# A change to a kernel

A Trainium2 kernel in raw Bass. Each change is traced through the code before it is run; then its result is given, and at the end why.

## The inputs

From the reference program:

~~~python
kernel_name = 'mk_xattn_ffn_d1_seqx_r2_e8ff2b'
~~~

The reference program's inputs, by name, type and shape:

~~~text
x: float32 [2, 2048, 512]
ctx_768: float32 [2, 77, 384]
L0_xattn_Wq: float32 [512, 1024]
L0_xattn_Wk: float32 [384, 1024]
L0_xattn_Wv: float32 [384, 1024]
L0_xattn_Wout: float32 [1024, 512]
L0_xattn_bout: float32 [512]
L0_ffn_W_r: float32 [512, 512]
L0_ffn_W_k: float32 [512, 512]
L0_ffn_W_v: float32 [512, 512]
L0_ffn_mu_r: float32 [512]
L0_ffn_mu_k: float32 [512]
~~~

## The kernel

This version passes the check below. Parts that the changes do not touch are left out, as marked.

~~~python
from contextlib import ExitStack
import concourse.bass as bass
from concourse import mybir
F32 = mybir.dt.float32
F32R = mybir.dt.float32r
ALU = mybir.AluOpType
ACT = mybir.ActivationFunctionType
X = mybir.AxisListType.X
P = 128
Q = 32
HEADS = 8
STRETCH = 1.5
EPS = 1e-5
BANK = 512
def xattn_ffn(nc, x, ctx_768, Wq, Wk, Wv, Wout, bout, W_r, W_k, W_v, mu_r, mu_k, out):
    batches, seq, D = x.shape
    C = ctx_768.shape[2]
    J = ctx_768.shape[0] * ctx_768.shape[1]
    inner = Wq.shape[1]
    DH = inner // HEADS
    assert DH == P and D == 4 * P and C % P == 0 and P < J < 2 * P
    DC = D // P
    CC = C // P
    TILES = batches * seq // P
    GROUP = 4
    GROUPS = TILES // GROUP
    GROUPS_PER_BATCH = seq // P // GROUP
    HPB = BANK // J
    HEAD_BANKS = [(b, min(b + HPB, HEADS)) for b in range(0, HEADS, HPB)]
    assert len(HEAD_BANKS) == 3 and GROUPS_PER_BATCH == 4
    SCALE = float(DH) ** -0.5
    HJ = HEADS * J
    QK = 2 * J
    FULL = QK // Q
    REST = QK - FULL * Q
    BLOCKS = FULL + 2
    WIDE = BLOCKS * Q
# ... lines 38 to 40 left out
    HIGH_ROWS = ONE1 + 1 - (FULL + 1) * Q
    SPLIT = J // Q
    FIRST = J - SPLIT * Q
    assert 0 < FIRST < Q and Q - REST < REST
    P_GROUPS = [(0, 4), (4, 8), (8, BLOCKS)]
    EARLY = HEAD_BANKS[1][1]
# ... lines 47 to 50 left out
    x_dram = nc.dram_tensor("x_rows", (TILES * P, D), F32, kind="Internal").ap()
    p_dram = nc.dram_tensor("prob_rows", (TILES * P, 4 * WIDE), F32, kind="Internal").ap()
    act_dram = nc.dram_tensor("square_rows", (TILES * P, D), F32, kind="Internal").ap()
    x2_dram = nc.dram_tensor("x2_rows", (TILES * P, D), F32, kind="Internal").ap()
    with ExitStack() as stack:
        base = -(-nc.sbuf_base // 64) * 64
        cursor = [base]
        def size_of(shape):
            n = 4
            for s in shape[1:]:
                n *= s
            return -(-n // 32) * 32
        def sb(name, shape, dt=F32, at=None):
            offset = cursor[0] if at is None else at
            if at is None:
                cursor[0] += size_of(shape)
            assert offset + size_of(shape) <= nc.sbuf_top, (name, offset, size_of(shape), nc.sbuf_top)
            return nc.alloc_sbuf_tensor_at(name, shape, dt, offset=offset)
# ... lines 69 to 81 left out
        normed = sb("normed", [P, D])
        normed2 = sb("normed2", [P, D])
        handed = sb("handed", [P, D])
        xT_hi = sb("xT_hi", [P, DC, P], F32R)
        at_xT = cursor[0]
        xT = sb("xT", [P, DC, P])
        xT_lo = sb("xT_lo", [P, DC, P], F32R, at=at_xT)
# ... lines 89 to 100 left out
        mixed, mixed_hi, mixed_lo = {}, {}, {}
# ... lines 102 to 107 left out
        act_handed = sb("act_handed", [P, D])
        at_actT = cursor[0]
        actT = sb("actT", [P, DC, P])
        act_lo = sb("act_lo", [P, DC, P], F32R, at=at_actT)
        act_hi = sb("act_hi", [P, DC, P], F32R)
# ... lines 113 to 116 left out
        xn2T = sb("xn2T", [P, DC, P + 1])
# ... lines 118 to 166 left out
        def bank(name):
            return stack.enter_context(nc.psum_tensor(name, [P, BANK], F32))
        S = [bank(f"scores{i}") for i in range(3)]
        T = [bank(f"ffn{i}") for i in range(3)]
        O = bank("attended")
        XB = bank("spare")
        def sem(name):
            return stack.enter_context(nc.semaphore(name))
# ... lines 175 to 201 left out
        xn_stored, xn_handed = sem("xn_stored"), sem("xn_handed")
        x_turned, xT_hi_ready, xT_ready = sem("x_turned"), sem("xT_hi_ready"), sem("xT_ready")
# ... lines 204 to 213 left out
        xn2_stored, xn2_handed, xn2T_ready = sem("xn2_stored"), sem("xn2_handed"), sem("xn2T_ready")
# ... lines 215 to 220 left out
        act_stored, act_landed, act_turned, act_hi_ready, act_split = (
            sem("act_stored"), sem("act_landed"), sem("act_turned"), sem("act_hi_ready"), sem("act_split"))
# ... lines 223 to 226 left out
        def begun(n):
            return not isinstance(n, int) or n >= 0
        def is_tile(t):
            return not isinstance(t, int) or 0 <= t < TILES
        def turned_by_pe(t):
            return isinstance(t, int) and t < 2
        def is_last(t):
            return isinstance(t, int) and t == TILES - 1
        def place(g, s):
            return 4 * g + s
        def comes_in_steps(t):
            return is_tile(t) and not (isinstance(t, int) and t < 6)
        def turns(eng, step):
            with eng.Fori(1, GROUPS - 1) as g:
                for s in range(GROUP):
                    step(g, s)
            for s in range(GROUP):
                step(GROUPS - 1, s)
            step(GROUPS, 0)
        def x_view(rows):
            return rows[:].rearrange("p (c k) -> p c k", k=P)
        def in_quarters(rows):
            return rows[:].rearrange("p (c q i) -> p c q i", q=4, i=Q)
        def by_quarter(rows):
            return rows[:].rearrange("p (q c i) -> p c q i", q=4, i=Q)
        def head_columns(h):
            return h // 2, slice((h % 2) * J, (h % 2 + 1) * J)
        def score_banks(t):
            return T if isinstance(t, int) and t == 1 else S
        WQ_BANKS = T + [XB]
        A_BANKS = [S, T]
        V_BANKS = [XB, T[0], T[1]]
        B_BANKS = [S[0], S[1], S[2], XB]
        LAST_BANKS = [XB, S[2]]
        block = stack.enter_context(nc.Block())
        @block.sync
        def _(sp):
            wq_rows = Wq.rearrange("(c p) n -> p c n", p=P)
            def load_rows(dst, src, loaded):
                sp.dma_start(dst[:], src.rearrange("(c p) n -> p c n", p=P)).then_inc(loaded, 16)
            def load_x_in(i):
                sp.dma_start(x_in[i][:], xt[i * P:(i + 1) * P, :]).then_inc(x_loaded[i], 16)
# ... lines 269 to 279 left out
            def load_quarters(w, src):
                rows = src.rearrange("(b i) (q k) -> q i b k", i=Q, q=4)
                for q in range(4):
                    sp.dma_start(raw_w[w][q * Q:(q + 1) * Q, :, :], rows[q]).then_inc(ffn_loaded[w], 16)
# ... lines 284 to 288 left out
            def load_bias():
                sp.wait_ge(bias_cleared, 1)
                bias = bout.rearrange("(a d) -> a d", a=1)
                for row in (ONE1 % Q, ONE2 % Q):
                    sp.dma_start(bias_rows[row:row + 1, :], bias).then_inc(bias_loaded, 16)
            def store_x(t):
                sp.wait_ge(xn_ready, t + 1)
                sp.dma_start(x_dram[bass.ds(t * P, P), :], normed[:]).then_inc(xn_stored, 16)
            def hand(dram, t, landed, to=handed):
                rows = dram[bass.ds(t * P, P), :].rearrange("(r i) (q k) -> q i r k", i=Q, q=4)
                for q in range(4):
                    sp.dma_start(to[q * Q:(q + 1) * Q, :].rearrange("i (r k) -> i r k", r=4), rows[q]
                                 ).then_inc(landed, 16)
            def hand_x(t):
                sp.wait_ge(xn_stored, 16 * (t - 1))
                if begun(t - 5):
                    sp.wait_ge(xn2T_ready, 1 if isinstance(t, int) and t == 5 else t - 3)
                elif begun(t - 3):
                    sp.wait_ge(x_turned, t)
                hand(x_dram, t, xn_handed)
            def store_probs(t):
                sp.wait_ge(probs_ready, t + 1)
                sp.dma_start(p_dram[bass.ds(t * P, P), :], probs[:].rearrange("p q k -> p (q k)")
                             ).then_inc(probs_stored, 16)
            def hand_probs(t):
                sp.wait_ge(probs_stored, 16 * (t + 1))
                if begun(t - 1):
                    sp.wait_ge(probs_turned, t)
                rows = p_dram[bass.ds(t * P, P), :].rearrange("(r i) (q k) -> q i r k", i=Q, q=4)
                for q in range(4):
                    sp.dma_start(probs_handed[q * Q:(q + 1) * Q, :, :], rows[q]).then_inc(probs_landed, 16)
            def store_x2(t):
                sp.wait_ge(xn2_ready, t + 1)
                sp.dma_start(x2_dram[bass.ds(t * P, P), :], normed2[:]).then_inc(xn2_stored, 16)
            def hand_x2(t):
                sp.wait_ge(xn2_stored, 16 * (t + 1))
                if not begun(t - 3):
                    sp.wait_ge(x_turned, 5 if t == 0 else 6)
                    if begun(t - 2):
                        sp.wait_ge(xn2T_ready, t)
                elif is_tile(t + 3):
                    sp.wait_ge(x_turned, t + 4)
                else:
                    sp.wait_ge(xn2T_ready, t)
                hand(x2_dram, t, xn2_handed)
            def store_squares(t):
                sp.wait_ge(square_ready, t + 1)
                sp.dma_start(act_dram[bass.ds(t * P, P), :], act[:]).then_inc(act_stored, 16)
            def hand_squares(t):
                sp.wait_ge(act_stored, 16 * (t + 1))
                if begun(t - 1):
                    sp.wait_ge(act_turned, t)
                hand(act_dram, t, act_landed, act_handed)
            def load_x(t, slot):
                sp.wait_ge(x2_ready, t - 3)
                sp.dma_start(x_in[slot][:], xt[bass.ds(t * P, P), :]).then_inc(x_loaded[slot], 16)
            def store(t, slot):
                sp.wait_ge(out_ready, t + 1)
                sp.dma_start(yt[bass.ds(t * P, P), :], x2[slot][:]).then_inc(stored[slot], 16)
            def store_last():
                rows = yt[(TILES - 1) * P:TILES * P, :]
                for i in range(2):
                    cols = slice(i * D // 2, (i + 1) * D // 2)
                    sp.wait_ge(last_ready, i + 1)
                    sp.dma_start(rows[:, cols], x2[3][:, cols]).then_inc(stored[3], 16)
            def step(g, s):
                t = place(g, s)
                if comes_in_steps(t + 3):
                    store_x(t + 3)
                store(t - 3, (s + 1) % 4)
                if comes_in_steps(t + 3):
                    hand_x(t + 3)
                if is_tile(t + 4):
                    load_x(t + 4, s)
                if is_tile(t + 2):
                    store_probs(t + 2)
                if is_tile(t - 1) and not is_last(t - 1):
                    store_squares(t - 1)
                if is_tile(t) and not is_last(t):
                    store_x2(t)
                if is_tile(t - 1) and not is_last(t - 1):
                    hand_squares(t - 1)
                if is_tile(t) and not is_last(t):
                    hand_x2(t)
                if is_tile(t + 2):
                    hand_probs(t + 2)
            load_bias()
            store_x(2)
            hand_x(2)
# ... lines 378 to 396 left out
            hand_x2(0)
            store_x(5)
            load_x(4, 0)
            store_probs(3)
            load_x(5, 1)
            hand_x(5)
            store_x2(1)
            hand_probs(3)
            hand_x2(1)
            load_x(6, 2)
            store_probs(4)
            store_squares(0)
            store_x2(2)
            hand_probs(4)
            hand_squares(0)
            hand_x2(2)
            store_x(6)
            store_squares(1)
            hand_x(6)
            hand_squares(1)
            store_probs(5)
            load_x(7, 3)
            hand_probs(5)
            store_x2(3)
            store(0, 0)
            hand_x2(3)
# ... lines 423 to 430 left out
        def _(te):
            def three_passes(psum, left, right, first, last):
                te.matmul(psum, left[0], right[0], start=first, stop=False)
                te.matmul(psum, left[0], right[1], start=False, stop=False)
                return te.matmul(psum, left[1], right[0], start=False, stop=last)
            def turn_x(t):
                te.wait_ge(xn_ready, t + 1)
                if begun(t - 1):
                    te.wait_ge(xT_ready, t)
                rows = normed2 if t else normed
                for c in range(DC):
                    last = te.transpose(O[:, c * P:(c + 1) * P], rows[:, c * P:(c + 1) * P], identity[:])
                last.then_inc(x_turned, 1)
            def scores(t):
                te.wait_ge(xT_ready, t + 1)
# ... lines 446 to 480 left out
            def ffn_rows(bank, parts, weights, meanwhile=None):
                for c in range(DC):
                    rows = tuple(p[:, c, :] for p in parts)
                    last = three_passes(bank[:], rows, tuple(w[:, c, :] for w in weights), c == 0, c == DC - 1)
                    if c == 0 and meanwhile:
                        meanwhile()
                return last
            def key_rows(t):
                if begun(t - 1):
                    te.wait_ge(relu_ready, t)
                else:
                    te.wait_ge(W_ready, DC)
                te.wait_ge(mixed_split["k"], t + 1)
                ffn_rows(T[1], (mixed_hi["k"], mixed_lo["k"]), WT["k"]).then_inc(k_done, 1)
            def gate_rows(t, meanwhile=None):
                if begun(t - 1):
                    te.wait_ge(gate_ready, t)
                else:
                    te.wait_ge(W_ready, 2 * DC)
                te.wait_ge(mixed_split["r"], t + 1)
                ffn_rows(T[0], (mixed_hi["r"], mixed_lo["r"]), WT["r"], meanwhile).then_inc(r_done, 1)
            def value_rows(t):
                if begun(t - 1):
                    te.wait_ge(gated, t)
                else:
                    te.wait_ge(W_ready, 3 * DC)
                te.wait_ge(act_split, t + 1)
                ffn_rows(T[2], (act_hi, act_lo), WT["v"]).then_inc(kv_done, 1)
            def turn_last_x2():
                te.wait_ge(xn2_ready, TILES)
                te.wait_ge(exp_done, 3 * TILES)
                for c in range(DC):
                    last = te.transpose(S[0][:, c * P:(c + 1) * P], normed2[:, c * P:(c + 1) * P], identity[:])
                last.then_inc(last_turned, 1)
            def turn_last_squares():
                te.wait_ge(square_ready, TILES)
                for c in range(DC):
                    last = te.transpose(S[1][:, c * P:(c + 1) * P], normed[:, c * P:(c + 1) * P], identity[:])
                last.then_inc(act_turned, 1)
            def last_value_rows():
                te.wait_ge(act_split, TILES)
                for i, bank in enumerate(LAST_BANKS):
                    cols = slice(i * D // 2, (i + 1) * D // 2)
                    for c in range(DC):
                        last = three_passes(bank[:, 0:D // 2], (act_hi[:, c, :], act_lo[:, c, :]),
                                            tuple(w[:, c, cols] for w in WT["v"]), c == 0, c == DC - 1)
                    last.then_inc(last_done, 1)
            def step(g, s):
                t = place(g, s)
                if is_tile(t + 2):
                    scores(t + 2)
                if is_tile(t):
                    attend(t)
                if is_last(t):
                    value_rows(t - 3)
                key_rows(t - 1)
                gate_rows(t - 1, turn_last_x2 if is_last(t) else None)
                if is_last(t - 1):
                    turn_last_squares()
                if not is_last(t + 1):
                    value_rows(t - 2)
                if is_last(t - 1):
                    last_value_rows()
# ... lines 544 to 565 left out
            def keep_busy(n):
                for _ in range(n):
                    te.matmul(T[0][:, 0:P], normed[:, 0:P], normed[:, 0:P], start=True, stop=True)
# ... lines 569 to 651 left out
        def _(act_e):
            copy = nc.scalar.copy
            def x_norm(t, slot):
                act_e.wait_ge(shift1_ready, t + 1)
                if begun(t - 3):
                    act_e.wait_ge(xn_stored, 16 * (t - 2))
                elif begun(t - 2):
                    act_e.wait_ge(x_turned, 1)
                to = x_view((normed, normed2)[t]) if turned_by_pe(t) else by_quarter(normed)
                rows = x_in[slot] if slot is not None else x_early[t - 4]
                rows = x_view(rows) if turned_by_pe(t) else in_quarters(rows)
                nc.scalar.activation(to, rows, ACT.Identity, bias=shift1[:], scale=rstd1[:]).then_inc(xn_ready, 1)
            def x2_norm(t, slot):
                act_e.wait_ge(shift2_ready, t + 1)
                if begun(t - 1):
                    act_e.wait_ge(xn2_stored, 16 * t)
                else:
                    act_e.wait_ge(x_turned, 2)
                to = in_quarters(normed2) if is_last(t) else normed2[:]
                rows = by_quarter(x2[slot]) if is_last(t) else x2[slot][:]
                nc.scalar.activation(to, rows, ACT.Identity, bias=shift2[:], scale=rstd2[:]).then_inc(xn2_ready, 1)
            def x_hi(t):
                act_e.wait_ge(x_turned, t + 1)
                if begun(t - 2):
                    act_e.wait_ge(scores_done, 3 * t)
                copy((x1T[0] if isinstance(t, int) and t == 1 else xT_hi)[:], x_view(O) if turned_by_pe(t) else xT[:]).then_inc(xT_hi_ready, 1)
            def exponentials(t, b):
                h0, h1 = HEAD_BANKS[b]
                if b == 0:
                    if begun(t - 1):
                        act_e.wait_ge(probs_stored, 16 * t)
                act_e.wait_ge(max_ready, 3 * t + b + 1)
                for h in range(h0, h1):
                    q, cols = head_columns(h)
                    last = nc.scalar.activation(probs[:, q, cols], score_banks(t)[b][:, (h - h0) * J:(h - h0 + 1) * J],
                                                ACT.Exp, bias=neg_max[:, h:h + 1], accum_out=row_sum[:, h:h + 1])
                last.then_inc(exp_done, 1)
            def normalise_early(t):
                act_e.wait_ge(inv_ready, 2 * t + 1)
                for h in range(EARLY):
                    q, cols = head_columns(h)
                    last = nc.scalar.mul(probs[:, q, cols], probs[:, q, cols], inv_sum[:, h:h + 1])
                last.then_inc(normalised_early, 1)
            def pack_hi(t):
                act_e.wait_ge(normalised_early, t + 1)
                act_e.wait_ge(normalised_late, t + 1)
                rest = probs[:, :, FULL * Q:QK]
                copy(probs_high[:, :, HIGH1:HIGH1 + REST], rest)
                copy(probs_high[:, :, HIGH2:HIGH2 + REST], rest).then_inc(high_ready, 1)
            def probs_hi(t, g):
                c0, c1 = P_GROUPS[g]
                if g == 0:
                    act_e.wait_ge(probs_turned, t + 1)
                    if begun(t - 1):
                        act_e.wait_ge(attended, t)
                copy(pT_hi[:, c0:c1, :], pT[:, c0:c1, :]).then_inc(pT_hi_ready, 1)
            def mixed_high(w, t):
                act_e.wait_ge(mixed_ready[w], t + 1)
                copy(mixed_hi[w][:], mixed[w][:]).then_inc(mixed_hi_ready[w], 1)
            def squares_hi(t):
                act_e.wait_ge(act_turned, t + 1)
                if begun(t - 1):
                    act_e.wait_ge(kv_done, t)
                copy(act_hi[:], x_view(S[1]) if is_last(t) else actT[:]).then_inc(act_hi_ready, 1)
            def squares(t):
                act_e.wait_ge(k_done, t + 1)
                if is_last(t):
                    act_e.wait_ge(xn_stored, 16 * (TILES - 2))
                if begun(t - 1):
                    act_e.wait_ge(act_stored, 16 * t)
                nc.scalar.activation(act[:], T[1][:], ACT.Relu).then_inc(relu_ready, 1)
                act_e.wait_ge(relu_ready, t + 1)
                to, rows = (in_quarters(normed), by_quarter(act)) if is_last(t) else (act[:], act[:])
                nc.scalar.activation(to, rows, ACT.Square).then_inc(square_ready, 1)
            def open_gate(t, half):
                act_e.wait_ge(r_done, t + 1)
                if begun(t - 2):
                    act_e.wait_ge(out_ready, t - 1)
                nc.scalar.activation(gate[half][:], T[0][:], ACT.Tanh, scale=0.5).then_inc(gate_ready, 1)
            def weights_hi(w):
                for c in range(DC):
                    act_e.wait_ge(W_turned, 3 * DC if w == "k" else DC * "krv".index(w) + DC)
                    if w == "v":
                        nc.scalar.mul(WT[w][0][:, c, :], turned_w[w][:, c, :], 0.5).then_inc(W_hi_ready, 1)
                    else:
                        copy(WT[w][0][:, c, :], turned_w[w][:, c, :]).then_inc(W_hi_ready, 1)
            def values_hi(c):
                act_e.wait_ge(B_done, c + 1)
                bank = B_BANKS[c % len(B_BANKS)]
                if c < FULL:
                    copy(B_hi[:, c, :], bank[:]).then_inc(B_hi_ready, 1)
                else:
                    copy(B_packed[:, 0, :], bank[:]).then_inc(packed_ready, 1)
            def packed_values_hi():
                act_e.wait_ge(packed_rows_ready, 1)
                copy(packed_high[:], packed_rows[:]).then_inc(packed_hi_ready, 1)
            def step(g, s):
                t = place(g, s)
                if comes_in_steps(t + 3):
                    x_norm(t + 3, (s + 3) % 4)
                if not is_last(t) and not is_last(t - 1):
                    squares_hi(t - 2)
                if is_tile(t + 2):
                    exponentials(t + 2, 0)
                mixed_high("k", t - 1)
                if is_tile(t + 2):
                    exponentials(t + 2, 1)
                mixed_high("r", t - 1)
                if is_tile(t + 2):
                    exponentials(t + 2, 2)
                    normalise_early(t + 2)
                if is_tile(t + 3):
                    x_hi(t + 3)
                if is_tile(t + 2):
                    pack_hi(t + 2)
                if is_last(t):
                    x2_norm(t, s)
                if is_last(t) or is_last(t - 1):
                    squares_hi(t - 2)
                squares(t - 1)
                if is_tile(t) and not is_last(t):
                    x2_norm(t, s)
                if is_tile(t + 1):
                    for i in range(3):
                        probs_hi(t + 1, i)
                open_gate(t - 1, (s + 1) % 2)
                if is_last(t - 1):
                    squares_hi(t - 1)
            nc.scalar.dma_start(ctx1[:], ctx_rows[P:J, :]).then_inc(ctx_loaded, 16)
            act_e.wait_ge(ctxT_turned, 1)
            copy(ctxT[:], XB[:, 0:CC * J].rearrange("p (c j) -> p c j", j=J)).then_inc(ctxT_ready, 1)
            for b, (h0, h1) in enumerate(HEAD_BANKS):
                act_e.wait_ge(keys_shifted, b + 1)
# ... lines 785 to 788 left out
            for h in range(1, HEADS, 2):
                act_e.wait_ge(wq_turned, h + 1)
                copy(wqT[:, h, :], WQ_BANKS[h % len(WQ_BANKS)][:]).then_inc(wqT_odd_ready, 1)
            for c in range(DC):
                for b, (h0, h1) in enumerate(HEAD_BANKS):
                    act_e.wait_ge(A_done, 3 * c + b + 1)
                    copy(A_hi[:, c, h0 * J:h1 * J], A_BANKS[c % 2][b][:, 0:(h1 - h0) * J]).then_inc(A_hi_ready, 1)
                if c == 0:
                    x_norm(0, 0)
# ... lines 798 to 853 left out
            pack_hi(4)
            squares(0)
            x2_norm(2, 2)
            for i in range(3):
                probs_hi(3, i)
            mixed_high("k", 1)
            open_gate(0, 0)
            mixed_high("r", 1)
            x_norm(6, 2)
            for b in range(2):
                exponentials(5, b)
            squares_hi(0)
            exponentials(5, 2)
            normalise_early(5)
            squares(1)
            x_hi(6)
            pack_hi(5)
            mixed_high("k", 2)
            open_gate(1, 1)
            mixed_high("r", 2)
            squares_hi(1)
# ... lines 875 to 881 left out
        def _(dve):
            v = nc.vector
            def low_part(dst, value, hi):
                return v.tensor_tensor(dst, value, hi.bitcast(F32), ALU.subtract)
            def statistics(rows, raw, stats, raw_ready, stats_ready, t):
                v.bn_stats(raw[:], rows[:]).then_inc(raw_ready, 1)
                dve.wait_ge(raw_ready, t + 1)
                dve.nop(nofuse=True)
                v.bn_aggr(stats[:], raw[:]).then_inc(stats_ready, 1)
            def x_statistics(t, slot, loads):
                if slot is None:
                    dve.wait_ge(early_loaded[t - 4], 16)
                else:
                    dve.wait_ge(x_loaded[slot], 16 * loads)
                if begun(t - 1):
                    dve.wait_ge(shift1_ready, t)
                statistics(x_in[slot] if slot is not None else x_early[t - 4], raw1, stats1, raw1_ready, stats1_ready, t)
            def turn_blocks(dst, src, width):
                blocks = "p (r k i) -> p r k i"
                return v.transpose(dst.rearrange("p k (r i) -> p r k i", i=Q),
                                   src.rearrange(blocks, r=4, k=width, i=Q))
            def x_turn(t):
                dve.wait_ge(xn_handed, 64 * (t - 1))
                dve.wait_ge(scores_done, 3 * t)
                turn_blocks(xT[:], handed[:], DC).then_inc(x_turned, 1)
            def x_lo(t):
                dve.wait_ge(xT_hi_ready, t + 1)
                hi, lo = x1T if isinstance(t, int) and t == 1 else (xT_hi, xT_lo)
                low_part(lo[:], x_view(O) if turned_by_pe(t) else xT[:], hi[:]).then_inc(xT_ready, 1)
            def x2_turn(t):
                if begun(t - 1):
                    dve.wait_ge(halo_kept, t)
                    dve.wait_ge(mixed_ready["r"], t)
                if is_last(t):
                    dve.wait_ge(last_turned, 1)
                    v.tensor_copy(xn2T[:, :, 1:P + 1], x_view(S[0])).then_inc(xn2T_ready, 1)
                    return
                dve.wait_ge(xn2_handed, 64 * (t + 1))
                turn_blocks(xn2T[:, :, 1:P + 1], handed[:], DC).then_inc(xn2T_ready, 1)
            def squares_turn(t):
                dve.wait_ge(act_landed, 64 * (t + 1))
                if begun(t - 1):
                    dve.wait_ge(kv_done, t)
                turn_blocks(actT[:], act_handed[:], DC).then_inc(act_turned, 1)
            def squares_lo(t):
                dve.wait_ge(act_hi_ready, t + 1)
                low_part(act_lo[:], x_view(S[1]) if is_last(t) else actT[:], act_hi[:]).then_inc(act_split, 1)
            def probs_turn(t):
                dve.wait_ge(probs_landed, 64 * (t + 1))
                if begun(t - 1):
                    dve.wait_ge(attended, t)
                else:
                    dve.wait_ge(packed_rows_ready, 1)
                turn_blocks(pT[:], probs_handed[:].rearrange("p r k -> p (r k)"), BLOCKS).then_inc(probs_turned, 1)
            def probs_lo(t, g):
                c0, c1 = P_GROUPS[g]
                c1 = min(c1, FULL)
                dve.wait_ge(pT_hi_ready, 3 * t + g + 1)
                low_part(pT_lo[:, c0:c1, :], pT[:, c0:c1, :], pT_hi[:, c0:c1, :]).then_inc(pT_ready, 1)
            def maxima(t, b):
                h0, h1 = HEAD_BANKS[b]
                dve.wait_ge(scores_done, 3 * t + b + 1)
                v.tensor_reduce(neg_max[:, h0:h1], score_banks(t)[b][:, 0:(h1 - h0) * J].rearrange("p (h j) -> p h j", j=J),
                                X, ALU.max, negate=True).then_inc(max_ready, 1)
            def inverse_early(t):
                dve.wait_ge(exp_done, 3 * t + 2)
                if begun(t - 1):
                    dve.wait_ge(normalised_early, t)
                v.reciprocal(inv_sum[:, 0:EARLY], row_sum[:, 0:EARLY]).then_inc(inv_ready, 1)
            def normalise_late(t):
                dve.wait_ge(exp_done, 3 * t + 3)
                v.reciprocal(inv_sum[:, EARLY:HEADS], row_sum[:, EARLY:HEADS]).then_inc(inv_ready, 1)
                dve.wait_ge(inv_ready, 2 * t + 2)
                heads = probs[:, EARLY // 2, 0:QK].rearrange("p (h j) -> p h j", j=J)
                scale = inv_sum[:, EARLY:HEADS].unsqueeze(2).to_broadcast([P, HEADS - EARLY, J])
                v.tensor_tensor(heads, heads, scale, ALU.mult).then_inc(normalised_late, 1)
            def pack_lo(t):
                dve.wait_ge(high_ready, t + 1)
                rest = probs[:, :, FULL * Q:QK]
                low_part(rest, rest, probs_high[:, :, HIGH1:HIGH1 + REST]).then_inc(probs_ready, 1)
            def add_x(t, g, slot):
                dve.wait_ge(attended, t + 1)
                if begun(t - 4):
                    dve.wait_ge(stored[slot], 16 * g)
                    dve.wait_ge(x_loaded[slot], 16 * g + 16)
                v.tensor_tensor(x2[slot][:], O[:], x_in[slot][:], ALU.add).then_inc(x2_ready, 1)
                dve.wait_ge(x2_ready, t + 1)
                if begun(t - 1):
                    dve.wait_ge(shift2_ready, t)
                statistics(x2[slot], raw2, stats2, raw2_ready, stats2_ready, t)
            def mix_change(t):
                dve.wait_ge(xn2T_ready, t + 1)
                if begun(t - 1):
                    dve.wait_ge(halo_ready, t)
                else:
                    dve.wait_ge(halo_zeroed, 1)
                v.tensor_tensor(delta[:], xn2T[:, :, 1:P + 1], xn2T[:, :, 0:P], ALU.subtract).then_inc(delta_ready, 1)
            def mix(w, t):
                dve.wait_ge(delta_ready, t + 1)
                if begun(t - 1):
                    dve.wait_ge(r_done if w == "r" else k_done, t)
                for c in range(DC):
                    last = v.scalar_tensor_tensor(out=mixed[w][:, c, :], in0=delta[:, c, :], scalar=mu[w][:, c:c + 1],
                                                  in1=xn2T[:, c, 0:P], op0=ALU.mult, op1=ALU.add)
                last.then_inc(mixed_ready[w], 1)
            def mixed_low(w, t):
                dve.wait_ge(mixed_hi_ready[w], t + 1)
                low_part(mixed_lo[w][:], mixed[w][:], mixed_hi[w][:]).then_inc(mixed_split[w], 1)
            def open_values(t, half):
                dve.wait_ge(gate_ready, t + 1)
                dve.wait_ge(kv_done, t + 1)
                v.scalar_tensor_tensor(out=gate[half][:], in0=gate[half][:], scalar=1.0, in1=T[2][:],
                                       op0=ALU.add, op1=ALU.mult).then_inc(gated, 1)
            def last_rows():
                dve.wait_ge(gate_ready, TILES)
                for i, bank in enumerate(LAST_BANKS):
                    cols = slice(i * D // 2, (i + 1) * D // 2)
                    dve.wait_ge(last_done, i + 1)
                    v.scalar_tensor_tensor(out=gate[1][:, cols], in0=gate[1][:, cols], scalar=1.0,
                                           in1=bank[:, 0:D // 2], op0=ALU.add, op1=ALU.mult).then_inc(last_gated, 1)
                    dve.wait_ge(last_gated, i + 1)
                    v.tensor_tensor(x2[3][:, cols], gate[1][:, cols], x2[3][:, cols], ALU.add).then_inc(last_ready, 1)
            def weights_turn(w, blocks):
                dve.wait_ge(ffn_loaded[w], 64)
                if w == "v":
                    dve.wait_ge(W_turned, 2 * DC)
                to = turned_w[w][:].rearrange("p k (b r i) -> p b r k i", r=4, i=Q)
                for b in blocks:
                    rows = raw_w[w][:, 4 * b:4 * b + 4, :].rearrange("p r (k i) -> p r k i", i=Q)
                    v.transpose(to[:, b], rows).then_inc(W_turned, 1)
            def weights_lo(w, chunks=range(DC)):
                for c in chunks:
                    hi, lo = WT[w][0][:, c, :], WT[w][1][:, c, :]
                    dve.wait_ge(W_hi_ready, DC * "krv".index(w) + c + 1)
                    if w == "v":
                        v.scalar_tensor_tensor(out=lo, in0=turned_w[w][:, c, :], scalar=0.5, in1=hi.bitcast(F32),
                                               op0=ALU.mult, op1=ALU.subtract).then_inc(W_ready, 1)
                    else:
                        low_part(lo, turned_w[w][:, c, :], hi).then_inc(W_ready, 1)
            def values_lo(c):
                dve.wait_ge(B_hi_ready, c + 1)
                low_part(B_lo[:, c, :], B_BANKS[c % len(B_BANKS)][:], B_hi[:, c, :]).then_inc(B_ready, 1)
            def pack_values():
                dve.wait_ge(bias_loaded, 32)
                dve.wait_ge(B_done, BLOCKS)
                v.tensor_tensor(packed_rows[:], B_BANKS[(FULL + 1) % len(B_BANKS)][:], bias_rows[:], ALU.add
                                ).then_inc(packed_rows_ready, 1)
            def pack_values_lo():
                dve.wait_ge(packed_hi_ready, 1)
                dve.wait_ge(rows_marked, 1)
                low_part(packed_part[:], packed_rows[:], packed_high[:]).then_inc(packed_lo_ready, 1)
                dve.wait_ge(packed_lo_ready, 1)
                v.tensor_scalar(packed_part[:], packed_part[:], low_rows[:], None, ALU.mult).then_inc(packed_part_ready, 1)
                dve.wait_ge(packed_part_ready, 1)
                v.scalar_tensor_tensor(out=B_packed[:, 1, :], in0=packed_high[:].bitcast(F32), scalar=high_rows[:],
                                       in1=packed_part[:], op0=ALU.mult, op1=ALU.add).then_inc(packed_ready, 1)
            def step(g, s):
                t = place(g, s)
                if comes_in_steps(t + 3):
                    x_statistics(t + 3, (s + 3) % 4, g + (s + 3) // 4 + 1)
                if not is_last(t) and not is_last(t - 1):
                    open_values(t - 3, (s + 1) % 2)
                    squares_turn(t - 2)
                if is_tile(t + 2):
                    maxima(t + 2, 0)
                x2_turn(t - 1)
                mix_change(t - 1)
                mix("k", t - 1)
                if is_last(t) or is_last(t - 1):
                    mixed_low("k", t - 1)
                if is_last(t):
                    add_x(t, g, s)
                if is_tile(t + 2):
                    maxima(t + 2, 1)
                mix("r", t - 1)
                if is_tile(t + 2):
                    maxima(t + 2, 2)
                    inverse_early(t + 2)
                if not is_last(t) and not is_last(t - 1):
                    mixed_low("k", t - 1)
                    squares_lo(t - 2)
                mixed_low("r", t - 1)
                if is_tile(t + 3):
                    x_turn(t + 3)
                if is_tile(t + 2):
                    normalise_late(t + 2)
                if is_tile(t + 3):
                    x_lo(t + 3)
                if is_tile(t + 2):
                    pack_lo(t + 2)
                if is_last(t - 1):
                    open_values(t - 3, (s + 1) % 2)
                if is_last(t) or is_last(t - 1):
                    squares_turn(t - 2)
                    squares_lo(t - 2)
                if is_last(t):
                    open_values(t - 3, (s + 1) % 2)
                elif is_tile(t):
                    add_x(t, g, s)
                if is_tile(t + 1):
                    probs_turn(t + 1)
                    for i in range(3):
                        probs_lo(t + 1, i)
                if is_last(t - 1):
                    squares_lo(t - 1)
                    open_values(t - 2, s % 2)
# ... lines 1088 to 1186 left out
            add_x(2, 0, 2)
            probs_turn(3)
            mix("k", 1)
            for i in range(3):
                probs_lo(3, i)
            mixed_low("k", 1)
            mix("r", 1)
            x_statistics(6, 2, 2)
            mixed_low("r", 1)
            for b in range(2):
                maxima(5, b)
            weights_lo("v", range(0, 2))
            squares_turn(0)
            maxima(5, 2)
            weights_lo("v", range(2, 4))
            inverse_early(5)
            squares_lo(0)
            x2_turn(2)
            normalise_late(5)
            mix_change(2)
            mix("k", 2)
            x_turn(6)
            x_lo(6)
            pack_lo(5)
            mix("r", 2)
            mixed_low("k", 2)
            mixed_low("r", 2)
            squares_turn(1)
            add_x(3, 0, 3)
# ... lines 1216 to 1223 left out
        def _(pool):
# ... lines 1225 to 1236 left out
            def x_root(t):
                inverse_root(stats1, var1, rstd1, shift1, stats1_ready, var1_ready, rstd1_ready, shift1_ready,
                             xn_ready, t)
            def x2_root(t):
                inverse_root(stats2, var2, rstd2, shift2, stats2_ready, var2_ready, rstd2_ready, shift2_ready,
                             xn2_ready, t)
            def keep_halo(t, pick):
                pool.wait_ge(xn2T_ready, t + 1)
                pool.nop(nofuse=True)
                gp.tensor_copy(halo[:, :, 1:4], xn2T[:, :, P:P + 1].to_broadcast([P, DC, 3])).then_inc(halo_kept, 1)
                pool.wait_ge(halo_kept, t + 1)
                pool.wait_ge(mixed_ready["r"], t + 1)
                pool.nop(nofuse=True)
                gp.tensor_copy(xn2T[:, :, 0:1], halo[:, :, bass.ds(pick, 1)]).then_inc(halo_ready, 1)
            def output(t, half, slot):
                pool.wait_ge(gated, t + 1)
                gp.tensor_tensor(x2[slot][:], gate[half][:], x2[slot][:], ALU.add).then_inc(out_ready, 1)
# ... lines 1254 to 1265 left out
            def step(g, s):
                t = place(g, s)
                if comes_in_steps(t + 3):
                    x_root(t + 3)
                if not is_last(t):
                    output(t - 3, (s + 1) % 2, (s + 1) % 4)
                if is_tile(t):
                    keep_halo(t - 1, g & (GROUPS_PER_BATCH - 1) if s == 0 else 1)
                if is_tile(t):
                    x2_root(t)
                if is_last(t):
                    output(t - 3, (s + 1) % 2, (s + 1) % 4)
                if is_last(t - 1):
                    output(t - 2, s % 2, (s + 2) % 4)
# ... lines 1280 to 1316 left out
_INS = ["x", "ctx_768", "L0_xattn_Wq", "L0_xattn_Wk", "L0_xattn_Wv", "L0_xattn_Wout", "L0_xattn_bout",
        "L0_ffn_W_r", "L0_ffn_W_k", "L0_ffn_W_v", "L0_ffn_mu_r", "L0_ffn_mu_k"]
def kernel(**inputs):
# ... lines 1320 to 1325 left out
    for name in _INS:
        a = _np.ascontiguousarray(inputs[name])
        arrays[f"in_{name}"] = a
        args.append(nc.dram_tensor(f"in_{name}", a.shape, _mybir.dt.from_np(a.dtype), kind="ExternalInput").ap())
    shape = inputs["x"].shape
    args.append(nc.dram_tensor("out_0", shape, _mybir.dt.float32, kind="ExternalOutput").ap())
# ... lines 1332 to 1335 left out
~~~

## The check

Each version is built for the chip and then run in the instruction-level simulator with its race detector on. The run must end, and the outputs must be finite and agree with the reference within bounds. A version can fail by a data race, a semaphore race, a deadlock, NaN or inf, wrong values, a read of memory that it has not written, or a refusal by the build. The simulator fills memory that was never written with NaN and refuses most reads of bytes that still belong to an earlier tile.

## Change 1, to the kernel above

~~~diff
--- before.py
+++ after.py
@@ -82,6 +82,7 @@
         normed = sb("normed", [P, D])
         normed2 = sb("normed2", [P, D])
         handed = sb("handed", [P, D])
+        handed2 = sb("handed2", [P, D])
         xT_hi = sb("xT_hi", [P, DC, P], F32R)
         at_xT = cursor[0]
         xT = sb("xT", [P, DC, P])
@@ -294,24 +295,23 @@
             def store_x(t):
                 sp.wait_ge(xn_ready, t + 1)
                 sp.dma_start(x_dram[bass.ds(t * P, P), :], normed[:]).then_inc(xn_stored, 16)
-            def hand(dram, t, landed, to=handed):
+            def hand(to, dram, t, landed):
                 rows = dram[bass.ds(t * P, P), :].rearrange("(r i) (q k) -> q i r k", i=Q, q=4)
                 for q in range(4):
                     sp.dma_start(to[q * Q:(q + 1) * Q, :].rearrange("i (r k) -> i r k", r=4), rows[q]
                                  ).then_inc(landed, 16)
             def hand_x(t):
                 sp.wait_ge(xn_stored, 16 * (t - 1))
-                if begun(t - 5):
-                    sp.wait_ge(xn2T_ready, 1 if isinstance(t, int) and t == 5 else t - 3)
-                elif begun(t - 3):
+                if begun(t - 3):
                     sp.wait_ge(x_turned, t)
-                hand(x_dram, t, xn_handed)
+                hand(handed, x_dram, t, xn_handed)
             def store_probs(t):
                 sp.wait_ge(probs_ready, t + 1)
                 sp.dma_start(p_dram[bass.ds(t * P, P), :], probs[:].rearrange("p q k -> p (q k)")
                              ).then_inc(probs_stored, 16)
             def hand_probs(t):
                 sp.wait_ge(probs_stored, 16 * (t + 1))
+                sp.nop(nofuse=True)
                 if begun(t - 1):
                     sp.wait_ge(probs_turned, t)
                 rows = p_dram[bass.ds(t * P, P), :].rearrange("(r i) (q k) -> q i r k", i=Q, q=4)
@@ -322,15 +322,9 @@
                 sp.dma_start(x2_dram[bass.ds(t * P, P), :], normed2[:]).then_inc(xn2_stored, 16)
             def hand_x2(t):
                 sp.wait_ge(xn2_stored, 16 * (t + 1))
-                if not begun(t - 3):
-                    sp.wait_ge(x_turned, 5 if t == 0 else 6)
-                    if begun(t - 2):
-                        sp.wait_ge(xn2T_ready, t)
-                elif is_tile(t + 3):
-                    sp.wait_ge(x_turned, t + 4)
-                else:
+                if begun(t - 1):
                     sp.wait_ge(xn2T_ready, t)
-                hand(x2_dram, t, xn2_handed)
+                hand(handed2, x2_dram, t, xn2_handed)
             def store_squares(t):
                 sp.wait_ge(square_ready, t + 1)
                 sp.dma_start(act_dram[bass.ds(t * P, P), :], act[:]).then_inc(act_stored, 16)
@@ -338,7 +332,7 @@
                 sp.wait_ge(act_stored, 16 * (t + 1))
                 if begun(t - 1):
                     sp.wait_ge(act_turned, t)
-                hand(act_dram, t, act_landed, act_handed)
+                hand(act_handed, act_dram, t, act_landed)
             def load_x(t, slot):
                 sp.wait_ge(x2_ready, t - 3)
                 sp.dma_start(x_in[slot][:], xt[bass.ds(t * P, P), :]).then_inc(x_loaded[slot], 16)
@@ -358,20 +352,20 @@
                 store(t - 3, (s + 1) % 4)
                 if comes_in_steps(t + 3):
                     hand_x(t + 3)
+                if is_tile(t + 1):
+                    hand_probs(t + 1)
+                if is_tile(t + 2):
+                    store_probs(t + 2)
                 if is_tile(t + 4):
                     load_x(t + 4, s)
-                if is_tile(t + 2):
-                    store_probs(t + 2)
+                if is_tile(t) and not is_last(t):
+                    store_x2(t)
                 if is_tile(t - 1) and not is_last(t - 1):
                     store_squares(t - 1)
                 if is_tile(t) and not is_last(t):
-                    store_x2(t)
+                    hand_x2(t)
                 if is_tile(t - 1) and not is_last(t - 1):
                     hand_squares(t - 1)
-                if is_tile(t) and not is_last(t):
-                    hand_x2(t)
-                if is_tile(t + 2):
-                    hand_probs(t + 2)
             load_bias()
             store_x(2)
             hand_x(2)
@@ -397,26 +391,25 @@
             hand_x2(0)
             store_x(5)
             load_x(4, 0)
+            hand_x(5)
             store_probs(3)
             load_x(5, 1)
-            hand_x(5)
             store_x2(1)
+            hand_x2(1)
             hand_probs(3)
-            hand_x2(1)
             load_x(6, 2)
-            store_probs(4)
             store_squares(0)
             store_x2(2)
-            hand_probs(4)
             hand_squares(0)
             hand_x2(2)
+            store_probs(4)
             store_x(6)
+            hand_x(6)
+            hand_probs(4)
             store_squares(1)
-            hand_x(6)
             hand_squares(1)
             store_probs(5)
             load_x(7, 3)
-            hand_probs(5)
             store_x2(3)
             store(0, 0)
             hand_x2(3)
@@ -518,11 +511,12 @@
                     last = te.transpose(S[1][:, c * P:(c + 1) * P], normed[:, c * P:(c + 1) * P], identity[:])
                 last.then_inc(act_turned, 1)
             def last_value_rows():
+                last_hi, last_lo = mixed_hi["k"], mixed_lo["k"]
                 te.wait_ge(act_split, TILES)
                 for i, bank in enumerate(LAST_BANKS):
                     cols = slice(i * D // 2, (i + 1) * D // 2)
                     for c in range(DC):
-                        last = three_passes(bank[:, 0:D // 2], (act_hi[:, c, :], act_lo[:, c, :]),
+                        last = three_passes(bank[:, 0:D // 2], (last_hi[:, c, :], last_lo[:, c, :]),
                                             tuple(w[:, c, cols] for w in WT["v"]), c == 0, c == DC - 1)
                     last.then_inc(last_done, 1)
             def step(g, s):
@@ -710,9 +704,12 @@
                 copy(mixed_hi[w][:], mixed[w][:]).then_inc(mixed_hi_ready[w], 1)
             def squares_hi(t):
                 act_e.wait_ge(act_turned, t + 1)
+                if is_last(t):
+                    copy(mixed_hi["k"][:], x_view(S[1])).then_inc(act_hi_ready, 1)
+                    return
                 if begun(t - 1):
                     act_e.wait_ge(kv_done, t)
-                copy(act_hi[:], x_view(S[1]) if is_last(t) else actT[:]).then_inc(act_hi_ready, 1)
+                copy(act_hi[:], actT[:]).then_inc(act_hi_ready, 1)
             def squares(t):
                 act_e.wait_ge(k_done, t + 1)
                 if is_last(t):
@@ -749,28 +746,25 @@
                 t = place(g, s)
                 if comes_in_steps(t + 3):
                     x_norm(t + 3, (s + 3) % 4)
-                if not is_last(t) and not is_last(t - 1):
-                    squares_hi(t - 2)
                 if is_tile(t + 2):
                     exponentials(t + 2, 0)
                 mixed_high("k", t - 1)
                 if is_tile(t + 2):
                     exponentials(t + 2, 1)
+                if not is_last(t) and not is_last(t - 1):
+                    squares_hi(t - 2)
                 mixed_high("r", t - 1)
                 if is_tile(t + 2):
                     exponentials(t + 2, 2)
                     normalise_early(t + 2)
+                    pack_hi(t + 2)
                 if is_tile(t + 3):
                     x_hi(t + 3)
-                if is_tile(t + 2):
-                    pack_hi(t + 2)
-                if is_last(t):
+                if is_tile(t):
                     x2_norm(t, s)
                 if is_last(t) or is_last(t - 1):
                     squares_hi(t - 2)
                 squares(t - 1)
-                if is_tile(t) and not is_last(t):
-                    x2_norm(t, s)
                 if is_tile(t + 1):
                     for i in range(3):
                         probs_hi(t + 1, i)
@@ -854,21 +848,21 @@
             pack_hi(4)
             squares(0)
             x2_norm(2, 2)
+            mixed_high("k", 1)
             for i in range(3):
                 probs_hi(3, i)
-            mixed_high("k", 1)
             open_gate(0, 0)
+            x_norm(6, 2)
             mixed_high("r", 1)
-            x_norm(6, 2)
             for b in range(2):
                 exponentials(5, b)
             squares_hi(0)
             exponentials(5, 2)
             normalise_early(5)
             squares(1)
+            mixed_high("k", 2)
+            pack_hi(5)
             x_hi(6)
-            pack_hi(5)
-            mixed_high("k", 2)
             open_gate(1, 1)
             mixed_high("r", 2)
             squares_hi(1)
@@ -917,7 +911,7 @@
                     v.tensor_copy(xn2T[:, :, 1:P + 1], x_view(S[0])).then_inc(xn2T_ready, 1)
                     return
                 dve.wait_ge(xn2_handed, 64 * (t + 1))
-                turn_blocks(xn2T[:, :, 1:P + 1], handed[:], DC).then_inc(xn2T_ready, 1)
+                turn_blocks(xn2T[:, :, 1:P + 1], handed2[:], DC).then_inc(xn2T_ready, 1)
             def squares_turn(t):
                 dve.wait_ge(act_landed, 64 * (t + 1))
                 if begun(t - 1):
@@ -925,7 +919,10 @@
                 turn_blocks(actT[:], act_handed[:], DC).then_inc(act_turned, 1)
             def squares_lo(t):
                 dve.wait_ge(act_hi_ready, t + 1)
-                low_part(act_lo[:], x_view(S[1]) if is_last(t) else actT[:], act_hi[:]).then_inc(act_split, 1)
+                if is_last(t):
+                    low_part(mixed_lo["k"][:], x_view(S[1]), mixed_hi["k"][:]).then_inc(act_split, 1)
+                    return
+                low_part(act_lo[:], actT[:], act_hi[:]).then_inc(act_split, 1)
             def probs_turn(t):
                 dve.wait_ge(probs_landed, 64 * (t + 1))
                 if begun(t - 1):
@@ -1039,47 +1036,49 @@
                 t = place(g, s)
                 if comes_in_steps(t + 3):
                     x_statistics(t + 3, (s + 3) % 4, g + (s + 3) // 4 + 1)
-                if not is_last(t) and not is_last(t - 1):
+                ends = is_last(t) or is_last(t - 1)
+                if not ends:
                     open_values(t - 3, (s + 1) % 2)
-                    squares_turn(t - 2)
                 if is_tile(t + 2):
                     maxima(t + 2, 0)
                 x2_turn(t - 1)
                 mix_change(t - 1)
                 mix("k", t - 1)
-                if is_last(t) or is_last(t - 1):
+                if ends:
                     mixed_low("k", t - 1)
                 if is_last(t):
                     add_x(t, g, s)
                 if is_tile(t + 2):
                     maxima(t + 2, 1)
+                if not ends:
+                    squares_turn(t - 2)
                 mix("r", t - 1)
                 if is_tile(t + 2):
                     maxima(t + 2, 2)
                     inverse_early(t + 2)
-                if not is_last(t) and not is_last(t - 1):
+                if not ends:
                     mixed_low("k", t - 1)
                     squares_lo(t - 2)
                 mixed_low("r", t - 1)
-                if is_tile(t + 3):
-                    x_turn(t + 3)
                 if is_tile(t + 2):
                     normalise_late(t + 2)
-                if is_tile(t + 3):
-                    x_lo(t + 3)
-                if is_tile(t + 2):
                     pack_lo(t + 2)
                 if is_last(t - 1):
                     open_values(t - 3, (s + 1) % 2)
-                if is_last(t) or is_last(t - 1):
+                if ends:
                     squares_turn(t - 2)
                     squares_lo(t - 2)
                 if is_last(t):
                     open_values(t - 3, (s + 1) % 2)
                 elif is_tile(t):
                     add_x(t, g, s)
+                if is_tile(t + 3):
+                    x_turn(t + 3)
                 if is_tile(t + 1):
                     probs_turn(t + 1)
+                if is_tile(t + 3):
+                    x_lo(t + 3)
+                if is_tile(t + 1):
                     for i in range(3):
                         probs_lo(t + 1, i)
                 if is_last(t - 1):
@@ -1187,29 +1186,29 @@
             add_x(2, 0, 2)
             probs_turn(3)
             mix("k", 1)
+            x_statistics(6, 2, 2)
             for i in range(3):
                 probs_lo(3, i)
             mixed_low("k", 1)
             mix("r", 1)
-            x_statistics(6, 2, 2)
+            maxima(5, 0)
             mixed_low("r", 1)
-            for b in range(2):
-                maxima(5, b)
-            weights_lo("v", range(0, 2))
+            maxima(5, 1)
             squares_turn(0)
             maxima(5, 2)
-            weights_lo("v", range(2, 4))
+            weights_lo("v", range(0, 2))
+            x2_turn(2)
             inverse_early(5)
             squares_lo(0)
-            x2_turn(2)
+            weights_lo("v", range(2, 4))
+            mix_change(2)
             normalise_late(5)
-            mix_change(2)
             mix("k", 2)
             x_turn(6)
+            mixed_low("k", 2)
+            pack_lo(5)
             x_lo(6)
-            pack_lo(5)
             mix("r", 2)
-            mixed_low("k", 2)
             mixed_low("r", 2)
             squares_turn(1)
             add_x(3, 0, 3)
@@ -1269,9 +1268,11 @@
                     x_root(t + 3)
                 if not is_last(t):
                     output(t - 3, (s + 1) % 2, (s + 1) % 4)
+                if is_last(t):
+                    x2_root(t)
                 if is_tile(t):
                     keep_halo(t - 1, g & (GROUPS_PER_BATCH - 1) if s == 0 else 1)
-                if is_tile(t):
+                if is_tile(t) and not is_last(t):
                     x2_root(t)
                 if is_last(t):
                     output(t - 3, (s + 1) % 2, (s + 1) % 4)
~~~

### Trace

**Step 1, the hunks.**
- `handed2`: new SBUF buffer [128, 512] F32, 2048 B per partition.
- `hand` has its arguments reordered. `hand_x` writes `handed` and waits for `x_turned >= t`. `hand_x2` writes `handed2` and waits for `xn2T_ready >= t`. `hand_probs` gains a nop between its two waits.
- SP step: `hand_probs(t + 1)` stands before `store_probs(t + 2)`, and the x2 operations come before the squares. The SP prologue is reordered, and `hand_probs(5)` goes.
- PE: `last_value_rows` reads `mixed_hi["k"]` and `mixed_lo["k"]`.
- ACT: the last `squares_hi` writes `mixed_hi["k"]`. `squares_hi`, `pack_hi` and `x2_norm` move in the step, and the prologue is reordered.
- DVE: `x2_turn` reads `handed2`. The last `squares_lo` writes `mixed_lo["k"]`. `squares_turn`, `x_turn` and `x_lo` move, and the prologue is reordered.
- Pool: the last `x2_root` goes ahead of `keep_halo`.

**Step 2, is `handed` overwritten while it is still read?** Its only reader is now `x_turn`. `hand_x(2)` is the first write. `hand_x(3)` waits for `x_turned >= 3`: two PE turns plus `x_turn(2)`, the reader of tile 2. At t = 7 it waits for 7, whose seventh increment is `x_turn(6)`. That turn itself waited for `xn_handed >= 64 * 5`, all four DMAs of `hand_x(6)`, so two handoffs never share a partial count. The Trainium skill's DMA page warns that an intermediate semaphore value shows nothing about which bytes have landed; only full multiples are used here. Closed by `sp.wait_ge(x_turned, t)`.

**Step 3, `handed2`.** Tile 0 has no earlier reader. `hand_x2(1)` waits for `xn2T_ready >= 1`, which is `x2_turn(0)`; that waited for 64. At t = 4 the wait is 4, by `x2_turn(3)`. The last tile goes through PE and `S[0]`, so `hand_x2` is skipped for it. Every read follows `xn2_handed >= 64 * (t + 1)`, and four DMAs fill 4 × 32 partitions of 512 columns. No unwritten byte is read.

**Step 4, the probability handoff count.** The prologue hands up to tile 4 and stores up to 5. The loop begins at t = 4 with `hand_probs(5)` and then `store_probs(6)`. At t = TILES - 2 it hands TILES - 1; at the next step `is_tile(t + 1)` is false. None is missing or doubled. `hand_probs(5)` waits for `probs_stored >= 96` (six stores) and `probs_turned >= 5` (`probs_turn(4)`). The nop touches no data.

**Step 5, can a middle step wait in a circle?** Take t = 8.
- SP: `store_x(11)` needs ACT `x_norm(11)`, which needs `x_statistics(11)` at the head of DVE's step. `store(5)` needs `open_values(5)`, also near that head. `hand_x(11)` needs `x_turn(10)` of step 7, and `hand_probs(9)` needs `probs_turn(8)` of step 7.
- DVE: `squares_turn(6)` follows `maxima(10, 1)`. ACT `squares_hi(6)` follows `exponentials(10, 1)`, which needs only that maximum. `inverse_early(10)` needs exponentials 0 and 1, already ahead of `squares_hi` on ACT. `squares_lo(6)` then finds `act_hi_ready`.
- ACT `pack_hi(10)` needs `normalise_late(10)`, which DVE reaches without `x_hi`. `add_x(8)` needs PE `attend(8)`, ahead of `key_rows(7)`.
- DVE `x_turn(11)`, `probs_turn(9)`, `x_lo(11)`: ACT's `x_hi(11)` needs the first, and `x_lo` needs `x_hi`. ACT `x2_norm(8)` needs `add_x(8)`, earlier on DVE, through Pool; it does not need `squares(7)`.
- SP `hand_x2(8)` needs `x2_turn(7)`, early in DVE's step 8. `store_squares(7)` needs ACT `squares(7)`, which waits on `key_rows(7)`. No arrow goes back.

**Step 6, the prologue.**
- `hand_x(5)` needs `x_turn(4)`; the old `hand_x2(0)`, earlier on SP, waited for `x_turned >= 5`, so that turn is reachable there.
- `hand_x2(1)` needs `x2_turn(0)`; the old `hand_x(5)` had that wait before `store_x2(1)`.
- `x_statistics(6, 2, 2)` needs `load_x(6, 2)`, which needs `add_x(2)`, just before it on DVE; the SP operations between need only earlier work.
- `mixed_high("k", 1)` before `probs_hi(3)` matches DVE's `mix("k", 1)` before `probs_lo(3)`.
- `store_probs(4)` now follows `hand_x2(2)`. That needs `x2_norm(2)`, before `exponentials(5, 0)` on ACT, so no circle arises.
- DVE `x_turn(6)`, `mixed_low("k", 2)`, `pack_lo(5)`, `x_lo(6)` follow ACT's `mixed_high("k", 2)`, `pack_hi(5)`, `x_hi(6)`.
- `maxima(5, 0)` now precedes `mixed_low("r", 1)`. If PE's prologue put `gate_rows(1)` before `scores(5)`, that would block. That PE order is left out, so this point stays open.

**Step 7, the reused mixing buffers.** Does the last `squares_hi` overwrite `mixed_hi["k"]` while `key_rows(TILES - 1)` reads it? ACT has passed `k_done >= TILES` in `squares(TILES - 1)`, and `act_turned >= TILES` also lies behind it. `mixed_lo["k"]` is written by DVE after `act_hi_ready >= TILES`, behind the same ACT wait. PE reads both after `act_split >= TILES`. The shapes are [P, DC, P] in F32R, as key_rows uses them. The dropped `kv_done` wait guarded `act_hi`, which is no longer written there; `value_rows(TILES - 2)` may still read it. Does `act_turned` mix DVE and PE increments? PE's last one needs `square_ready >= TILES`, and ACT passes `squares_hi(TILES - 2)`, hence DVE's last turn, before that square. Ordered.

**Step 8, banks.** `S[1]` is written by PE, then read by ACT after `act_turned`, then by DVE after `act_hi_ready`. The Trainium skill's PSUM page makes overlapping accesses by two engines to one bank an error; these are serial.

**Step 9, Pool at the last tile.** `x2_root(TILES - 1)` needs `add_x(TILES - 1)`, which DVE reaches before `mix("r", TILES - 2)` and without `keep_halo(TILES - 2)`: its `mix_change` needs only `halo_ready >= TILES - 2`, from the step before. `keep_halo` follows, and `x2_turn(TILES - 1)` one step later gets its `halo_kept`. No circle.

**Step 10, reordered writers.** `x_turn` still waits for `scores_done >= 3 * t` before it writes over `xT_lo`. `squares_turn` still waits for `kv_done` before it writes over `act_lo`. `x2_norm` still waits for `xn2_stored >= 16 * t` before it rewrites `normed2`. `mix_change(2)` comes after `mixed_ready["r"] >= 2`, so `delta` is free. Nothing loses its guard.

**Step 11, space.** 2 KiB are added. Most allocations are left out, so the total cannot be formed.

**Step 12, forecast.** No fault follows from the printed lines. The riskiest new access is the last write into `mixed_hi["k"]`, closed by `act_e.wait_ge(k_done, t + 1)` in `squares`. What remains open is the PE prologue order, then space. The version is expected to pass.

Verdict before the run: it passes the check (chance of passing: 80 in 100).

### Result

The version passed the check. It also gave the right result on a Trainium2 chip.

## Why change 1 passed

A near version failed with a data race:

~~~text
RaceCondition: Single-core race (core 0)
READ(handed_69) without proper synchronization with prior op WRITE(handed_69) that updates xn_handed to 208, but this READ only waited on xn_handed >= 192. The prior op is SDMA packets on HWDGE queue of SP (qSPDynamicHW) engines 0,1,2,3,4,5,6,7,8,9,10,11,12,13,14,15 (#73 on engine 0).
Prior Instruction I-247 :  SP DMACopy wait:S[x_turned]>=5 out=[dt.float32@handed_69_set:[[512, 32], [128, 4], [1, 128]]] in=[dt.float32@x_rows_set+327680:[[512, 32], [16384, 4], [1, 128]]] queue=qSPDynamicHW mode=Copy oob_is_err=True cce_op=AluOpType.bypass single_packet=False ant_dge_precooked=True  update:S[xn_handed]+=16
[cut]
~~~

From that version to this one:

~~~diff
--- before.py
+++ after.py
@@ -303,5 +303,4 @@
             def hand_x(t):
                 sp.wait_ge(xn_stored, 16 * (t - 1))
-                sp.nop(nofuse=True)
                 if begun(t - 3):
                     sp.wait_ge(x_turned, t)
@@ -313,4 +312,5 @@
             def hand_probs(t):
                 sp.wait_ge(probs_stored, 16 * (t + 1))
+                sp.nop(nofuse=True)
                 if begun(t - 1):
                     sp.wait_ge(probs_turned, t)
@@ -912,5 +912,5 @@
                     return
                 dve.wait_ge(xn2_handed, 64 * (t + 1))
-                turn_blocks(xn2T[:, :, 1:P + 1], handed[:], DC).then_inc(xn2T_ready, 1)
+                turn_blocks(xn2T[:, :, 1:P + 1], handed2[:], DC).then_inc(xn2T_ready, 1)
             def squares_turn(t):
                 dve.wait_ge(act_landed, 64 * (t + 1))
~~~

The easiest place to break was the removal of the cross waits on `handed`. Before the change, `handed` served both streams: `hand_x` waited for `xn2T_ready` from t = 5, and the early `hand_x2` calls waited for `x_turned >= 5` or 6. Now `hand_x` guards `handed` only by `sp.wait_ge(x_turned, t)`. That is enough only if `x_turn` is the sole reader of `handed`. The line `turn_blocks(xn2T[:, :, 1:P + 1], handed2[:], DC)` makes it so. `handed2` has its own pair: `hand_x2` waits for `xn2T_ready >= t`, and `x2_turn` waits for `64 * (t + 1)`.

The near version had `handed[:]` in that call. Its message shows a write with `x_turned>=5` and source offset 327680 = 5 × 128 × 512, so it is `hand_x(5)`. Its count 208 = 3 × 64 + 16 marks the first of its four DMAs. The reader had waited only for 192, which is `x_turn(4)`'s threshold. The message is cut before the reader's name, but no `x_turn` fits: `x_turn(4)` ends before `x_turned` reaches 5, which the write waits for, and `x_turn(5)` waits for 256. The only other printed reader is `x2_turn`, and `x2_turn(0)` waits on `xn2_handed` only for `hand_x2(0)`, which stands before `hand_x(5)` on SP, so that wait does not cover this write. The rule comes from the message: a DMA's write and an engine's read of the same bytes need waits that order one after the other. The chip also gave the right result for this version; no chip run of the near version is shown.

The trace in hindsight. Steps 2 and 3 decided it: "Its only reader is now `x_turn`", with `handed2` under its own count. This is the property whose loss the near version shows. Step 12 instead ranked the write to `mixed_hi["k"]` as riskiest; its closing by `k_done` is sound.

Step 6 has one slip: `add_x(2)`, "just before it on DVE". `probs_turn(3)` and `mix("k", 1)` stand between it and `x_statistics(6, 2, 2)`; no circle follows, since `hand_probs(3)` precedes `load_x(6, 2)` on SP.

The F32R type of the mixing buffers in step 7 rested on left-out allocations. The pass settles the doubts left open in steps 6 and 11, the PE prologue order and the space.

To carry over. When a shared staging buffer is split in two and the cross waits are dropped, check that every reader of the second stream names the new buffer, because the remaining waits may order each stream only against its own reader.
